# A change to a kernel

A Trainium2 kernel in Tile. Each change is traced through the code before it is run; then its result is given, and at the end why.

## The kernel

This version passes the check below. Parts that the changes do not touch are left out, as marked.

~~~python
from contextlib import ExitStack
import concourse.bass as bass
import concourse.tile as tile
from concourse import mybir
from concourse.masks import make_identity
from concourse._compat import with_exitstack
F32 = mybir.dt.float32
AF = mybir.ActivationFunctionType
ALU = mybir.AluOpType
# ... lines 10 to 34 stand in the diff
    x, cond = a["x"], a["ctx_768"]
    w = {k[len("L0_xattn_"):]: v for k, v in a.items() if k.startswith("L0_xattn_")}
    B, S, D = x.shape
    T, DC = cond.shape[1:]
    DA = w["sa_wq"].shape[1]
    DF = w["ff_w2"].shape[0]
    DH = 64
    NPAIR = DA // (2 * DH)
    HP = NPAIR // 2
    NT = S // P
    GT = 4
    NG = NT // GT
    NC = D // P
    CC = DC // 2
    KP = T // 2
    KB = 32
    NB = -(-T // KB)
    VC = 2 * P
    HB = 512
    QG = 2 * KB
    QH = S // 2
    GH = QH // QG
    NK = HB // KB
# ... lines 58 to 74 stand in the diff
            t = const.tile([P, GT, D], F32, tag=f"x{b}{g}", name=f"x{b}{g}")
            nc.sync.dma_start(
                out=t, in_=x[b, g * GT * P:(g + 1) * GT * P, :].rearrange("(t p) d -> p t d", p=P)
            )
# ... lines 79 to 85 stand in the diff
        nc.scalar.dma_start(out=rows[r:r + k, :], in_=w[n].rearrange("(r p) -> r p", p=P))
# ... lines 87 to 96 stand in the diff
        nc.sync.dma_start(out=t, in_=src.rearrange("(c p) f -> p c f", p=p))
        return t
    def load_slice(name, c0, n, p):
        return load_rows(wpool, name[3:], f"{name}_{c0}", w[name][:, c0:c0 + n], p)
    wsl, wo = {}, {}
    def load_pair(kind, pr):
        p = P if kind == "sa" else CC
        wsl[kind, pr, "q"] = load_slice(kind + "_wq", pr * P, P, P)
        wsl[kind, pr, "k"] = load_slice(kind + "_wk", pr * P, P, p)
        if kind == "sa":
            wsl[kind, pr, "v"] = load_slice(kind + "_wv", pr * P, P, p)
        elif pr % 2 == 0:
            wsl[kind, pr, "v"] = load_slice(kind + "_wv", pr * P, VC, p)
    def load_out(kind):
        wo[kind] = load_rows(const, "wo", kind + "_wo", w[kind + "_wo"], P)
    load_pair("sa", 0)
    load_pair("sa", 1)
    load_out("sa")
    ident = const.tile([P, P], F32, tag="ident", name="ident")
    make_identity(nc, ident)
    eps = const.tile([P, 1], F32, tag="eps", name="eps")
    nc.gpsimd.memset(eps, EPS)
    cols = const.tile([P, n_rows], F32, tag="cols", name="cols")
    pt = mm_tile("p_rows")
    nc.tensor.transpose(pt[:, :n_rows], rows, ident[:n_rows, :n_rows])
    nc.vector.tensor_copy(cols, pt[:, :n_rows])
    hT, vs, qk, oT = {}, {}, {}, {}
    def norm_pieces(kind, b):
        ln, bo = {"sa": ("ln1", "sa_bo"), "ca": ("ln2", "ca_bo"), "ff": ("ln3", "ff_b2")}[kind]
        g0, b0 = row_of[ln + "_g"], row_of[ln + "_b"]
        st = {}
        def stats(t):
            if t == 0:
                st["mv"] = small.tile([P, NT, 2], F32, tag="mv", name=f"mv_{ln}_{b}")
            s6 = small.tile([P, 6], F32, tag="st", name=f"st_{ln}_{b}_{t}")
            nc.vector.bn_stats(s6, xt[b, t // GT][:, t % GT, :])
            nc.vector.bn_aggr(st["mv"][:, t, :], s6)
        def deviations():
            std = small.tile([P, NT], F32, tag="std", name=f"std_{ln}_{b}")
            nc.scalar.activation(std, st["mv"][:, :, 1], AF.Sqrt, bias=eps)
            st["rstd"] = small.tile([P, NT], F32, tag="rstd", name=f"rstd_{ln}_{b}")
            nc.vector.reciprocal(st["rstd"], std)
            st["off"] = small.tile([P, NT], F32, tag="off", name=f"off_{ln}_{b}")
            nc.vector.scalar_tensor_tensor(
                st["off"], st["mv"][:, :, 0], -1.0, st["rstd"], op0=ALU.mult, op1=ALU.mult
            )
            st["hT"] = p2.tile([P, NC, S], F32, tag="hT", name=f"hT_{ln}_{b}")
            hT[kind, b] = st["hT"]
# ... lines 145 to 151 stand in the diff
                    st["xn"][:, i, :], xg[:, i, :], AF.Identity,
                    bias=st["off"][:, t:t + 1], scale=st["rstd"][:, t:t + 1],
                )
        def turn(g, c):
            xg, xn = xt[b, g], st["xn"]
            if c == 0:
                nc.gpsimd.tensor_tensor(
                    xg, xg, bias[bo].unsqueeze(1).to_broadcast([P, GT, D]), ALU.add
                )
            ph = mm_tile(f"ph_{ln}_{b}_{g}_{c}")
            for i in range(GT):
# ... lines 163 to 169 stand in the diff
        pieces = [lambda t=t: stats(t) for t in range(NT)] + [deviations]
        for g in range(NG):
            pieces += [lambda g=g, i0=i0: normalize(g, i0) for i0 in range(0, GT, 2)]
            pieces += [lambda g=g, c=c: turn(g, c) for c in range(NC)]
        return pieces
    def project_half(dst, name, wt, h, n, mul=None):
        pq = mm_tile(f"p{name}_{n}")
        for c in range(NC):
            nc.tensor.matmul(
                pq, lhsT=wt[:, c, :], rhs=h[:, c, n * HB:(n + 1) * HB],
                start=(c == 0), stop=(c == NC - 1),
            )
        if mul is None:
            dk = dst.rearrange("p (h n j) -> p n h j", h=2, j=KB)[:, n * NK // 2:(n + 1) * NK // 2]
            return lambda: nc.scalar.copy(dk, pq.rearrange("p (n h j) -> p n h j", h=2, j=KB))
        return lambda: nc.scalar.activation(dst[:, n * HB:(n + 1) * HB], pq, AF.Copy, scale=mul)
    def project_self_values(v, wt, h, b, pr, n):
        pv = mm_tile(f"pv_sa{b}_{pr}_{n}")
# ... lines 188 to 194 left out
        own = slice(n * GT, (n + 1) * GT)
        def store():
            nc.scalar.copy(v[:, own, 0, :], pv.rearrange("p (t d) -> p t d", d=P))
            nc.sync.dma_start(out=v[:QG, own, 1, :], in_=v[QG:, own, 0, :])
            nc.sync.dma_start(out=v[QG:, own, 1, :], in_=v[:QG, own, 0, :])
        return store
    def self_pieces(b, pr):
        t = {}
        def start():
# ... lines 204 to 210 stand in the diff
                start()
            return project_half(t["q"], f"q_sa{b}_{pr}", wsl["sa", pr, "q"], t["h"], n, scale)
        def k(n):
            return project_half(t["k"], f"k_sa{b}_{pr}", wsl["sa", pr, "k"], t["h"], n)
        def v(n):
            return project_self_values(t["v"], wsl["sa", pr, "v"], t["h"], b, pr, n)
        return [lambda f=f, n=n: f(n) for f in (q, k, v) for n in range(2)]
    def out_piece(kind, b, half, t):
        o = oT[kind, b, half]
        py = mm_tile(f"py_{kind}{b}_{half}_{t}")
        for i in range(HP):
            nc.tensor.matmul(
                py[:, :D], lhsT=o[:, i, t * P:(t + 1) * P], rhs=wo[kind][:, half * HP + i, :],
                start=(i == 0), stop=(i == HP - 1),
            )
        xs = xt[b, t // GT][:, t % GT, :]
        def add():
            nc.vector.tensor_tensor(xs, py[:, :D], xs, ALU.add)
        add.adds = True
        return add
    def scores(u, q, k, g):
        sc = ps_s.tile([P, 2, HB], F32, tag="s", name=f"s_{u}")
        for a4 in range(4):
            a2, h = divmod(a4, 2)
            for j in range(2):
                r = slice(j * DH, (j + 1) * DH)
                c = g * QG + a2 * KB
                nc.tensor.matmul(
                    sc[a4 * KB:(a4 + 1) * KB, j, :], lhsT=q[r, c:c + KB],
                    rhs=k[r, h * HB:(h + 1) * HB], start=True, stop=True,
                    tile_position=(j * DH, a4 * KB),
# ... lines 242 to 248 stand in the diff
                accum_out=st[:, 0, 1, i, j:j + 1],
            )
        return pr
    def exchange(st):
        for a4 in range(4):
            o4 = a4 ^ 1
            nc.sync.dma_start(
                out=st[a4 * KB:(a4 + 1) * KB, 1], in_=st[o4 * KB:(o4 + 1) * KB, 0]
            )
    def join(u, st):
        dd = small.tile([P, 2, 4], F32, tag="dd", name=f"dd_{u}")
        neg = st[:, :, 0].rearrange("p s i j -> p s (i j)")
# ... lines 261 to 263 left out
        ee = small.tile([P, 2, 4], F32, tag="ee", name=f"ee_{u}")
# ... lines 265 to 267 left out
        den = small.tile([P, 4], F32, tag="den", name=f"den_{u}")
        nc.gpsimd.tensor_tensor(den, zz[:, 0, :], zz[:, 1, :], ALU.add)
        return ee, den
    def weigh(po, v, pT, t):
        for e in range(2):
            for a2 in range(2):
                r = slice(a2 * QG, (a2 + 1) * QG)
                n = 2 * t + (e ^ a2)
                for j in range(2):
                    nc.tensor.matmul(
                        po[a2][j * DH:(j + 1) * DH, :QH // 2],
                        lhsT=v[r, t, e, j * DH:(j + 1) * DH], rhs=pT[r, j * NK + n, :],
# ... lines 280 to 458 stand in the diff
                nc.tensor.matmul(
# ... lines 460 to 619 stand in the diff
    "L0_xattn_ln3_g", "L0_xattn_ln3_b",
    "L0_xattn_sa_wq", "L0_xattn_sa_wk", "L0_xattn_sa_wv", "L0_xattn_sa_wo", "L0_xattn_sa_bo",
    "L0_xattn_ca_wq", "L0_xattn_ca_wk", "L0_xattn_ca_wv", "L0_xattn_ca_wo", "L0_xattn_ca_bo",
    "L0_xattn_ff_w1", "L0_xattn_ff_b1", "L0_xattn_ff_w2", "L0_xattn_ff_b2",
]
def kernel(**inputs):
    import numpy as _np
    import concourse.bacc as _bacc
    from concourse.bass_utils import run_bass_kernel_spmd as _run
# ... lines 629 to 642 left out
~~~

## The check

Each version is built for the chip and then run in the instruction-level simulator with its race detector on. The run must end, and the outputs must be finite and agree with the reference within bounds. A version can fail by a data race, a semaphore race, a deadlock, NaN or inf, wrong values, a read of memory that it has not written, or a refusal by the build. The simulator fills memory that was never written with NaN and refuses most reads of bytes that still belong to an earlier tile. Tile gives a tile its slot at its first write; tiles of one tag take their slots in the order in which the code first writes them, while other ready work may be reordered; a deadlock over slots is found when the kernel is built. The race detector takes semaphore waits and drains, with what follows from them, as order. Queue order serves between TensorE's matmuls and transposes, except in the row-tile case below; on another engine it does not order a compute instruction's write after an earlier compute instruction's read, whatever the distance. It also counts as data races, when nothing orders them, two engines on one PSUM bank and 32-partition quadrant, reads included; two matmuls from different row tiles of one tiling mode into one bank and quadrant; and two Pool instructions in which different Q7 cores both read or both write the same 16 partitions, the cores being counted from each operand's start partition. A wait on an engine's compute instruction covers its earlier compute instructions. Most reads of SBUF or PSUM bytes last written under another tensor's name are refused, padding included.

## Change 1, to the kernel above

~~~diff
--- before.py
+++ after.py
@@ -10,25 +10,6 @@
 AX = mybir.AxisListType
 P = 128
 EPS = 1e-5
-class Pipeline:
-    def __init__(self):
-        self.now = 0
-        self.waiting = []
-    def later(self, steps, fn):
-        self.waiting.append((self.now + steps, fn))
-    def step(self, fn):
-        fn()
-        self.now += 1
-        self._run()
-    def _run(self):
-        due = [w for w in self.waiting if w[0] <= self.now]
-        self.waiting = [w for w in self.waiting if w[0] > self.now]
-        for _, fn in due:
-            fn()
-    def drain(self):
-        while self.waiting:
-            self.now += 1
-            self._run()
 @with_exitstack
 def tile_transformer_block(ctx: ExitStack, tc: tile.TileContext, a: dict, out: bass.AP):
     nc = tc.nc
@@ -58,17 +39,22 @@
     TG = HB // T
     NF = DF // P
     SH = GH // 2
+    TF = 2
     LAG = SH // 2
     scale = DH ** -0.5
     const = ctx.enter_context(tc.tile_pool(name="const", bufs=1))
     wpool = ctx.enter_context(tc.tile_pool(name="w", bufs=2))
     p2 = ctx.enter_context(tc.tile_pool(name="p2", bufs=2))
     small = ctx.enter_context(tc.tile_pool(name="small", bufs=4))
+    pt_ = ctx.enter_context(tc.tile_pool(name="pt", bufs=2))
+    pp_ = ctx.enter_context(tc.tile_pool(name="pp", bufs=6))
     ps_s = ctx.enter_context(tc.tile_pool(name="ps_s", bufs=2, space=bass.MemoryType.PSUM))
-    ps_m = ctx.enter_context(tc.tile_pool(name="ps_m", bufs=4, space=bass.MemoryType.PSUM))
-    pools = {}
+    ps_m = ctx.enter_context(tc.tile_pool(name="ps_m", bufs=2, space=bass.MemoryType.PSUM))
+    ps_o = ctx.enter_context(tc.tile_pool(name="ps_o", bufs=2, space=bass.MemoryType.PSUM))
     def mm_tile(name):
         return ps_m.tile([P, HB], F32, tag="mm", name=name)
+    def sum_tile(name):
+        return ps_o.tile([P, HB], F32, tag="po", name=name)
     xt = {}
     for b in range(B):
         for g in range(NG):
@@ -79,7 +65,7 @@
             xt[b, g] = t
     names = ["ln1_g", "ln1_b", "ln2_g", "ln2_b", "ln3_g", "ln3_b", "ff_b1"]
     n_rows = sum(w[n].shape[0] // P for n in names)
-    rows = const.tile([n_rows, P], F32, tag="rows", name="rows")
+    rows = pp_.tile([n_rows, P], F32, tag="P", name="rows")
     row_of, r = {}, 0
     for n in names:
         k = w[n].shape[0] // P
@@ -87,10 +73,11 @@
         row_of[n] = r
         r += k
     bias = {}
-    for n in ("sa_bo", "ca_bo", "ff_b2"):
-        t = const.tile([P, D], F32, tag=n, name=n)
-        nc.scalar.dma_start(out=t, in_=w[n].partition_broadcast(P))
-        bias[n] = t
+    def load_bias(n):
+        bias[n] = p2.tile([P, D], F32, tag="bias", name=n)
+        nc.scalar.dma_start(out=bias[n], in_=w[n].partition_broadcast(P))
+    load_bias("sa_bo")
+    load_bias("ca_bo")
     def load_rows(pool, tag, name, src, p):
         c = src.shape[0] // p
         t = pool.tile([p, c, src.shape[1]], F32, tag=tag, name=name)
@@ -145,7 +132,7 @@
         def normalize(g, i0):
             xg = xt[b, g]
             if i0 == 0:
-                st["xn"] = pools["p"].tile([P, GT, D], F32, tag="P", name=f"xn_{ln}_{b}_{g}")
+                st["xn"] = pp_.tile([P, GT, D], F32, tag="P", name=f"xn_{ln}_{b}_{g}")
             for i in range(i0, i0 + 2):
                 t = g * GT + i
                 nc.scalar.activation(
@@ -163,7 +150,7 @@
                 nc.tensor.transpose(
                     ph[:, i * P:(i + 1) * P], xn[:, i, c * P:(c + 1) * P], ident
                 )
-            nc.scalar.activation(
+            return lambda: nc.scalar.activation(
                 st["hT"][:, c, g * GT * P:(g + 1) * GT * P], ph, AF.Identity,
                 bias=cols[:, b0 + c:b0 + c + 1], scale=cols[:, g0 + c:g0 + c + 1],
             )
@@ -204,7 +191,7 @@
             t["h"] = hT["sa", b]
             t["q"] = p2.tile([P, S], F32, tag="QT", name=f"q_sa{b}_{pr}")
             t["k"] = p2.tile([P, S], F32, tag="KT", name=f"k_sa{b}_{pr}")
-            t["v"] = pools["sa"].tile([P, NT, 2, P], F32, tag="V", name=f"v_sa{b}_{pr}")
+            t["v"] = pt_.tile([P, NT, 2, P], F32, tag="V", name=f"v_sa{b}_{pr}")
             qk["sa", b, pr] = (t["q"], t["k"], t["v"])
         def q(n):
             if n == 0:
@@ -242,7 +229,7 @@
                 )
         return sc
     def exponents(u, sc, st, i):
-        pr = pools["p"].tile([P, 2, HB], F32, tag="P", name=f"p_{u}")
+        pr = pp_.tile([P, 2, HB], F32, tag="P", name=f"p_{u}")
         for j in range(2):
             nc.scalar.activation(
                 pr[:, j, :], sc[:, j, :], AF.Exp, bias=st[:, 0, 0, i, j:j + 1],
@@ -280,179 +267,181 @@
                         start=(t == 0 and e == 0), stop=(t == NT - 1 and e == 1),
                         tile_position=(a2 * QG, j * DH),
                     )
-    def self_attention():
-        units = [(b, pr) for b in range(B) for pr in range(NPAIR)]
-        slots = 2 * SH * len(units)
-        work, side = [], []
-        stores, adds, joins, groups = [], [], [], []
-        halves = {}
-        def run(piece):
-            s = piece()
-            if s is not None:
-                (adds if getattr(s, "adds", False) else stores).append(s)
-        def scale_groups(u, st, members):
-            ee, den = join(u, st)
-            def reciprocals():
-                rd = small.tile([P, 4], F32, tag="rd", name=f"rd_{u}")
-                nc.vector.reciprocal(rd, den)
-                for i, pr in enumerate(members):
-                    for j in range(2):
-                        c = 2 * i + j
-                        nc.gpsimd.tensor_scalar(
-                            pr[:, j, :], pr[:, j, :], rd[:, c:c + 1], ee[:, 0, c:c + 1],
-                            op0=ALU.mult, op1=ALU.mult,
-                        )
-                    groups.append(pr)
-            return reciprocals
-        def turn_groups(p):
-            h, g = divmod(p, SH)
-            if g == 0:
-                halves[h] = pools["sa"].tile([P, 2 * NK, QH // 2], F32, tag="pT", name=f"pT_{h}")
+    work, side = [], []
+    stores, adds = [], []
+    def run(piece):
+        done = piece()
+        if done is not None:
+            (adds if getattr(done, "adds", False) else stores).append(done)
+    def flush(queue):
+        for fn in queue:
+            fn()
+        queue.clear()
+    def run_work(n):
+        for _ in range(min(n, len(work))):
+            run(work.pop(0))
+    def run_side(n):
+        for _ in range(min(n, len(side))):
+            run(side.pop(0))
+    def out_pieces(kind, b, half, tiles):
+        work.extend(lambda t=t: out_piece(kind, b, half, t) for t in tiles)
+    units = [(b, pr) for b in range(B) for pr in range(NPAIR)]
+    NU = len(units)
+    SA = 2 * SH * NU
+    joins, groups, halves = [], [], {}
+    def scale_groups(u, st, members):
+        ee, den = join(u, st)
+        def reciprocals():
+            rd = small.tile([P, 4], F32, tag="rd", name=f"rd_{u}")
+            nc.vector.reciprocal(rd, den)
+            for i, pr in enumerate(members):
+                for j in range(2):
+                    c = 2 * i + j
+                    nc.gpsimd.tensor_scalar(
+                        pr[:, j, :], pr[:, j, :], rd[:, c:c + 1], ee[:, 0, c:c + 1],
+                        op0=ALU.mult, op1=ALU.mult,
+                    )
+                groups.append(pr)
+        return reciprocals
+    def turn_groups(p):
+        h, g = divmod(p, SH)
+        if g == 0:
+            halves[h] = pt_.tile([P, 2 * NK, QH // 2], F32, tag="pT", name=f"pT_{h}")
+        for i in range(2):
+            c = (2 * g + i) * KB
+            nc.vector.transpose(
+                halves[h][:, :, c:c + KB], groups.pop(0).rearrange("p j (n k) -> p (j n) k", k=KB)
+            )
+    def self_values(h, part):
+        b, pr = units[h // 2]
+        if part == 0:
+            halves[h, "po"] = [sum_tile(f"po_{h}_{a2}") for a2 in range(2)]
+            if pr % HP == 0 and h % 2 == 0:
+                oT["sa", b, pr // HP] = pt_.tile([P, HP, S], F32, tag="oT", name=f"o_sa{b}_{pr}")
+        po = halves[h, "po"]
+        for t in range(NT // 2 * part, NT // 2 * (part + 1)):
+            weigh(po, qk["sa", b, pr][2], halves[h], t)
+        if part == 0:
+            return None
+        dst = oT["sa", b, pr // HP][:, pr % HP, (h % 2) * QH:(h % 2 + 1) * QH]
+        def store():
+            for a2 in range(2):
+                nc.scalar.copy(
+                    dst.rearrange("p (g a i) -> p g a i", a=2, i=KB)[:, :, a2, :],
+                    po[a2][:, :QH // 2].rearrange("p (g i) -> p g i", i=KB),
+                )
+        return store
+    def self_first(p):
+        b, pr = units[p // (2 * SH)]
+        g = p % (2 * SH)
+        q, k, _ = qk["sa", b, pr]
+        st = small.tile([P, 2, 2, 2, 2], F32, tag="st8", name=f"st_{p}")
+        sc = [scores(f"{p}_{i}", q, k, 2 * g + i) for i in range(2)]
+        for i in range(2):
+            nc.vector.tensor_reduce(st[:, 0, 0, i, :], sc[i], AX.X, ALU.max, negate=True)
+        def then():
+            members = [exponents(f"{p}_{i}", sc[i], st, i) for i in range(2)]
+            late = scale_groups(*joins.pop(0)) if joins else None
+            exchange(st)
+            joins.append((p, st, members))
+            return late
+        return then
+    def self_beside(ui):
+        if ui + 2 < NU:
+            load_pair("sa", units[ui + 2][1])
+        else:
+            load_pair("ca", ui + 2 - NU)
+        if ui + 1 < NU:
+            work.extend(self_pieces(*units[ui + 1]))
+        else:
+            work.extend(cross_pieces(*units[0]))
+        if ui >= HP:
+            ob, oh = divmod((ui - HP) // HP, 2)
+            t0 = (ui % HP) * 2
+            out_pieces("sa", ob, oh, (t0, t0 + 1))
+        if ui == 1:
+            side.extend(norm_pieces("sa", 1))
+        if ui == NPAIR:
+            side.extend(context_pieces())
+        if ui == NPAIR + HP:
+            side.extend(norm_pieces("ca", 0))
+    def self_drain(p):
+        late = scale_groups(*joins.pop(0)) if joins else None
+        if p - LAG < SA:
+            turn_groups(p - LAG)
+        if late:
+            late()
+        h, hg = divmod(p, SH)
+        if hg >= LAG and h - 1 < 2 * NU:
+            run(lambda: self_values(h - 1, hg - LAG))
+    CG = [(t, min(TG, NT - t)) for t in range(0, NT, TG)]
+    CA = len(CG) * NU
+    ctxT = const.tile([CC, 2, B * T], F32, tag="ctxT", name="ctxT")
+    crossed, pTc = {}, {}
+    def context_pieces():
+        t = {}
+        def load(b):
+            t[b] = pp_.tile([KP, 2, DC], F32, tag="P", name=f"cn{b}")
+            nc.sync.dma_start(out=t[b], in_=cond[b].rearrange("(t p) d -> p t d", p=KP))
+        def turn(b, c):
+            pc = mm_tile(f"pc{b}{c}")
             for i in range(2):
-                c = (2 * g + i) * KB
-                nc.vector.transpose(
-                    halves[h][:, :, c:c + KB], groups.pop(0).rearrange("p j (n k) -> p (j n) k", k=KB)
-                )
-        def value_piece(h, part):
-            b, pr = units[h // 2]
-            if part == 0:
-                halves[h, "po"] = [mm_tile(f"po_{h}_{a2}") for a2 in range(2)]
-                if pr % HP == 0 and h % 2 == 0:
-                    oT["sa", b, pr // HP] = pools["sa"].tile(
-                        [P, HP, S], F32, tag="oT", name=f"o_sa{b}_{pr // HP}"
-                    )
-            po = halves[h, "po"]
-            for t in range(NT // 2 * part, NT // 2 * (part + 1)):
-                weigh(po, qk["sa", b, pr][2], halves[h], t)
-            if part == 0:
-                return None
-            dst = oT["sa", b, pr // HP][:, pr % HP, (h % 2) * QH:(h % 2 + 1) * QH]
-            def store():
-                for a2 in range(2):
-                    nc.scalar.copy(
-                        dst.rearrange("p (g a i) -> p g a i", a=2, i=KB)[:, :, a2, :],
-                        po[a2][:, :QH // 2].rearrange("p (g i) -> p g i", i=KB),
-                    )
-            return store
-        def beside(ui):
-            if ui + 2 < len(units):
-                load_pair("sa", units[ui + 2][1])
-            if ui + 1 < len(units):
-                nb, npr = units[ui + 1]
-                work.extend(self_pieces(nb, npr))
-            if ui >= HP:
-                ob, oh = divmod((ui - HP) // HP, 2)
-                t0 = (ui % HP) * 2
-                work.extend(lambda t=t: out_piece("sa", ob, oh, t) for t in (t0, t0 + 1))
-            if ui == 1:
-                side.extend(norm_pieces("sa", 1))
-            if ui == NPAIR + HP:
-                side.extend(norm_pieces("ca", 0))
-        with tc.manual_schedule():
-            for p in range(slots + SH + 1):
-                ui, g = divmod(p, 2 * SH)
-                h, hg = divmod(p, SH)
-                more = p < slots
-                late = None
-                if more:
-                    b, pr = units[ui]
-                    if g == 0:
-                        beside(ui)
-                    q, k, _ = qk["sa", b, pr]
-                    st = small.tile([P, 2, 2, 2, 2], F32, tag="st8", name=f"st_{p}")
-                    sc = [scores(f"{p}_{i}", q, k, 2 * g + i) for i in range(2)]
-                    for i in range(2):
-                        nc.vector.tensor_reduce(
-                            st[:, 0, 0, i, :], sc[i], AX.X, ALU.max, negate=True
-                        )
-                for store in stores:
-                    store()
-                stores.clear()
-                if more:
-                    members = [exponents(f"{p}_{i}", sc[i], st, i) for i in range(2)]
-                if joins:
-                    late = scale_groups(*joins.pop(0))
-                if more:
-                    exchange(st)
-                    joins.append((p, st, members))
-                if 0 <= p - LAG < slots:
-                    turn_groups(p - LAG)
-                for add in adds:
-                    add()
-                adds.clear()
-                if late:
-                    late()
-                if hg >= LAG:
-                    if 0 <= h - 1 < 2 * len(units):
-                        run(lambda: value_piece(h - 1, hg - LAG))
-                else:
-                    for _ in range(2):
-                        if work:
-                            run(work.pop(0))
-                if side:
-                    run(side.pop(0))
-        for t in range(NT):
-            out_piece("sa", B - 1, 1, t)()
-        for piece in norm_pieces("ca", B - 1):
-            piece()
-    flip = [0]
-    def evacuate(dst, src):
-        flip[0] ^= 1
-        if flip[0]:
-            nc.scalar.copy(dst, src)
-        else:
-            nc.vector.tensor_copy(dst, src)
-    def load_context():
-        ctxT = pools["c"].tile([CC, 2, B * T], F32, tag="ctxT", name="ctxT")
-        for b in range(B):
-            cn = pools["p"].tile([KP, 2, DC], F32, tag="P", name=f"cn{b}")
-            nc.scalar.dma_start(out=cn, in_=cond[b].rearrange("(t p) d -> p t d", p=KP))
-            for c in range(2):
-                pc = mm_tile(f"pc{b}{c}")
-                for t in range(2):
-                    nc.tensor.transpose(
-                        pc[:CC, t * KP:(t + 1) * KP], cn[:, t, c * CC:(c + 1) * CC],
-                        ident[:KP, :KP],
-                    )
-                evacuate(ctxT[:, c, b * T:(b + 1) * T], pc[:CC, :T])
-        return ctxT
-    def project_values(b, n, ctxT):
-        v = pools["c"].tile([P, NB, VC], F32, tag="V", name=f"v_ca{b}_{n}")
-        nc.gpsimd.memset(v[:, NB - 1, :], 0.0)
-        for t in range(0, T, P):
-            m = min(P, T - t)
-            vn = pools["c"].tile([P, VC], F32, tag="vn", name=f"vn{b}_{n}_{t}")
-            pv = mm_tile(f"pv_ca{b}_{t}_{n}")
+                nc.tensor.transpose(
+                    pc[:CC, i * KP:(i + 1) * KP], t[b][:, i, c * CC:(c + 1) * CC], ident[:KP, :KP]
+                )
+            return lambda: nc.scalar.copy(ctxT[:, c, b * T:(b + 1) * T], pc[:CC, :T])
+        return [f for b in range(B) for f in (
+            lambda b=b: load(b), lambda: None, lambda b=b: turn(b, 0), lambda b=b: turn(b, 1))]
+    def cross_pieces(b, pr):
+        t = {}
+        def q(n):
+            if n == 0:
+                t["q"] = p2.tile([P, S], F32, tag="QT", name=f"q_ca{b}_{pr}")
+                t["k"] = p2.tile([P, T], F32, tag="KT", name=f"k_ca{b}_{pr}")
+                if pr % 2 == 0:
+                    vs["ca", b] = pt_.tile([P, NB, VC], F32, tag="V", name=f"v_ca{b}_{pr}")
+                    nc.gpsimd.memset(vs["ca", b][:, NB - 1, :], 0.0)
+                qk["ca", b, pr] = (t["q"], t["k"], vs["ca", b], pr % 2 * P)
+            return project_half(t["q"], f"q_ca{b}_{pr}", wsl["ca", pr, "q"], hT["ca", b], n, scale)
+        def keys(n, pk):
             for c in range(2):
                 nc.tensor.matmul(
-                    pv[:m, :VC], lhsT=ctxT[:, c, b * T + t:b * T + t + m],
-                    rhs=wsl["ca", 2 * n, "v"][:, c, :], start=(c == 0), stop=(c == 1),
-                )
-            evacuate(vn[:m, :], pv[:m, :VC])
-            for k in range(0, m, KB):
-                r = min(KB, m - k)
-                for a4 in range(P // KB):
-                    nc.sync.dma_start(
-                        out=v[a4 * KB:a4 * KB + r, (t + k) // KB, :], in_=vn[k:k + r, :]
-                    )
-        return v
-    def project_cross(b, pr, ctxT):
-        q = p2.tile([P, S], F32, tag="QT", name=f"q_ca{b}_{pr}")
-        for n in range(S // HB):
-            project_half(q, f"q_ca{b}_{pr}", wsl["ca", pr, "q"], hT["ca", b], n, scale)()
-        k = p2.tile([P, T], F32, tag="KT", name=f"k_ca{b}_{pr}")
-        pk = mm_tile(f"pk_ca{b}_{pr}")
-        for c in range(2):
-            nc.tensor.matmul(
-                pk[:, :T], lhsT=wsl["ca", pr, "k"][:, c, :],
-                rhs=ctxT[:, c, b * T:(b + 1) * T], start=(c == 0), stop=(c == 1),
-            )
-        evacuate(k, pk[:, :T])
-        if pr % 2 == 0:
-            vs["ca", b] = project_values(b, pr // 2, ctxT)
-        qk["ca", b, pr] = (q, k, vs["ca", b], pr % 2 * P)
-    def cross_softmax(u, q, k, t0, nt):
-        sc = ps_s.tile([P, 2, HB], F32, tag="s", name=f"sc_{u}")
+                    pk[:, n:n + T], lhsT=wsl["ca", pr, "k"][:, c, :],
+                    rhs=ctxT[:, c, b * T:(b + 1) * T], start=(c == 0), stop=(c == 1),
+                )
+            return lambda: nc.scalar.copy(t["k"], pk[:, n:n + T])
+        def values(t0, pv):
+            v = vs["ca", b]
+            m = min(P, T - t0)
+            for c in range(2):
+                nc.tensor.matmul(
+                    pv[:m, :VC], lhsT=ctxT[:, c, b * T + t0:b * T + t0 + m],
+                    rhs=wsl["ca", pr, "v"][:, c, :], start=(c == 0), stop=(c == 1),
+                )
+            def store():
+                vn = pp_.tile([P, VC], F32, tag="P", name=f"vn{b}_{pr}_{t0}")
+                nc.scalar.copy(vn[:m, :], pv[:m, :VC])
+                for k in range(0, m, KB):
+                    r = min(KB, m - k)
+                    for a4 in range(P // KB):
+                        nc.sync.dma_start(
+                            out=v[a4 * KB:a4 * KB + r, (t0 + k) // KB, :], in_=vn[k:k + r, :]
+                        )
+            return store
+        def first():
+            pk = mm_tile(f"pk_ca{b}_{pr}")
+            todo = [values(0, pk)] if pr % 2 == 0 else []
+            todo.append(keys(VC, pk))
+            return lambda: [fn() for fn in todo]
+        def second():
+            return values(P, mm_tile(f"pv_ca{b}_{pr}"))
+        return [lambda: q(0), lambda: q(1), first] + ([second] if pr % 2 == 0 else [])
+    def cross_first(c):
+        ui, n = divmod(c, len(CG))
+        b, pr = units[ui]
+        t0, nt = CG[n]
+        q, k, _, _ = qk["ca", b, pr]
+        sc = ps_s.tile([P, 2, HB], F32, tag="s", name=f"sc_{c}")
         for i in range(nt):
             for j in range(2):
                 r = slice(j * DH, (j + 1) * DH)
@@ -460,160 +449,220 @@
                     sc[:, j, i * T:(i + 1) * T], lhsT=q[r, (t0 + i) * P:(t0 + i + 1) * P],
                     rhs=k[r, :], start=True, stop=True,
                 )
-        neg = small.tile([P, 2, TG], F32, tag="neg", name=f"neg_{u}")
+        neg = small.tile([P, 2, TG], F32, tag="neg", name=f"neg_{c}")
         nc.vector.tensor_reduce(
             neg[:, :, :nt], sc[:, :, :nt * T].rearrange("p j (i k) -> p j i k", k=T), AX.X, ALU.max,
             negate=True,
         )
-        pr = pools["p"].tile([P, 2, TG, NB * KB], F32, tag="P", name=f"p_{u}")
-        nc.gpsimd.memset(pr[:, :, :, T:], 0.0)
-        den = small.tile([P, 2, TG], F32, tag="den", name=f"den_{u}")
-        for j in range(2):
-            for i in range(nt):
-                nc.scalar.activation(
-                    pr[:, j, i, :T], sc[:, j, i * T:(i + 1) * T], AF.Exp,
-                    bias=neg[:, j, i:i + 1], accum_out=den[:, j, i:i + 1],
-                )
-        rden = small.tile([P, 2, TG], F32, tag="rden", name=f"rden_{u}")
-        nc.vector.reciprocal(rden[:, :, :nt], den[:, :, :nt])
-        for j in range(2):
-            for i in range(nt):
-                nc.gpsimd.tensor_scalar(
-                    pr[:, j, i, :T], pr[:, j, i, :T], rden[:, j, i:i + 1], 1.0,
-                    op0=ALU.mult, op1=ALU.mult,
-                )
-        return pr
-    def cross_transpose(pr, pT, t0, nt):
+        def then():
+            pr_ = pp_.tile([P, 2, TG, NB * KB], F32, tag="P", name=f"p_{c}")
+            nc.gpsimd.memset(pr_[:, :, :, T:], 0.0)
+            den = small.tile([P, 2, TG], F32, tag="den", name=f"den_{c}")
+            for j in range(2):
+                for i in range(nt):
+                    nc.scalar.activation(
+                        pr_[:, j, i, :T], sc[:, j, i * T:(i + 1) * T], AF.Exp,
+                        bias=neg[:, j, i:i + 1], accum_out=den[:, j, i:i + 1],
+                    )
+            def late():
+                rden = small.tile([P, 2, TG], F32, tag="rden", name=f"rden_{c}")
+                nc.vector.reciprocal(rden[:, :, :nt], den[:, :, :nt])
+                for j in range(2):
+                    for i in range(nt):
+                        nc.gpsimd.tensor_scalar(
+                            pr_[:, j, i, :T], pr_[:, j, i, :T], rden[:, j, i:i + 1], 1.0,
+                            op0=ALU.mult, op1=ALU.mult,
+                        )
+                crossed[c] = pr_
+            return late
+        return then
+    def cross_turn(c):
+        ui, n = divmod(c, len(CG))
+        t0, nt = CG[n]
+        pr_ = crossed.pop(c)
         for j in range(2):
             nc.vector.transpose(
-                pT[:, j, :, t0 * KB:(t0 + nt) * KB].rearrange("p n (i q) -> p i n q", q=KB),
-                pr[:, j, :nt, :].rearrange("p i (n k) -> p i n k", k=KB),
-            )
-    def cross_values(u, pT, v, v0, dst):
-        po = [mm_tile(f"po_{u}_{a4}") for a4 in range(P // KB)]
+                pTc["ring"][:, ui % 3, j, :, t0 * KB:(t0 + nt) * KB].rearrange(
+                    "p n (i q) -> p i n q", q=KB),
+                pr_[:, j, :nt, :].rearrange("p i (n k) -> p i n k", k=KB),
+            )
+    def cross_values(ui, part):
+        b, pr = units[ui]
+        _, _, v, v0 = qk["ca", b, pr]
+        if part == 0 and pr % HP == 0:
+            oT["ca", b, pr // HP] = pt_.tile([P, HP, S], F32, tag="oT", name=f"o_ca{b}_{pr}")
+        quarters = (2 * part, 2 * part + 1)
+        po = {a4: sum_tile(f"poc_{ui}_{a4}") for a4 in quarters}
         for n in range(NB):
-            for a4 in range(P // KB):
+            for a4 in quarters:
                 r = slice(a4 * KB, (a4 + 1) * KB)
                 for j in range(2):
                     nc.tensor.matmul(
                         po[a4][j * DH:(j + 1) * DH, :NT * KB],
-                        lhsT=v[r, n, v0 + j * DH:v0 + (j + 1) * DH], rhs=pT[r, j, n, :],
-                        start=(n == 0), stop=(n == NB - 1),
+                        lhsT=v[r, n, v0 + j * DH:v0 + (j + 1) * DH],
+                        rhs=pTc["ring"][r, ui % 3, j, n, :], start=(n == 0), stop=(n == NB - 1),
                         tile_position=(a4 * KB, j * DH),
                     )
-        for a4 in range(P // KB):
-            for half in range(2):
-                evacuate(
-                    dst[half].rearrange("p (t a q) -> p t a q", a=P // KB, q=KB)[:, :, a4, :],
-                    po[a4][:, half * GT * KB:(half + 1) * GT * KB].rearrange(
-                        "p (t q) -> p t q", q=KB),
-                )
-    def cross_out(b, g):
-        for i in range(GT):
-            py = mm_tile(f"py_ca{b}_{g}_{i}")
-            for pr in range(NPAIR):
+        dst = oT["ca", b, pr // HP][:, pr % HP, :].rearrange(
+            "p (t a q) -> p t a q", a=P // KB, q=KB)
+        def store():
+            for a4 in quarters:
+                nc.vector.tensor_copy(
+                    dst[:, :, a4, :], po[a4][:, :NT * KB].rearrange("p (t q) -> p t q", q=KB)
+                )
+        return store
+    def cross_beside(ui):
+        if ui + 2 < NU:
+            load_pair("ca", units[ui + 2][1])
+        if ui + 1 < NU:
+            work.extend(cross_pieces(*units[ui + 1]))
+        if ui in (2, 3):
+            out_pieces("sa", B - 1, 1, range((ui - 2) * GT, (ui - 1) * GT))
+        if ui == 4:
+            load_out("ca")
+            side.extend(norm_pieces("ca", B - 1))
+        if ui > HP:
+            ob, oh = divmod((ui - HP - 1) // HP, 2)
+            t0 = ((ui - HP - 1) % HP) * 2
+            out_pieces("ca", ob, oh, (t0, t0 + 1))
+        if ui == NPAIR + HP + 1:
+            side.extend(norm_pieces("ff", 0))
+    def cross_drain(c):
+        n = c - 2
+        if 0 <= n < CA:
+            cross_turn(n)
+    def cross_weigh(c):
+        for part in range(2):
+            ui, n = divmod(c - len(CG) - 2 - part, len(CG))
+            if n == 0 and 0 <= ui < NU:
+                run(lambda: cross_values(ui, part))
+    NBL = NT // TF
+    FF = B * NBL * NF
+    gated, sums = [], {}
+    def load_gated():
+        wf = pt_.tile([P, 2 * NK, QH // 2], F32, tag="pT", name="wf").rearrange("p a b -> p (a b)")
+        n1 = NC * 2 * DF
+        w1 = wf[:, :n1].rearrange("p (c f) -> p c f", c=NC)
+        w2 = wf[:, n1:n1 + NF * D].rearrange("p (f d) -> p f d", f=NF)
+        for c in range(NC):
+            nc.sync.dma_start(out=w1[:, c, :], in_=w["ff_w1"][c * P:(c + 1) * P, :])
+        nc.sync.dma_start(out=w2, in_=w["ff_w2"].rearrange("(f p) d -> p f d", p=P))
+        return w1, w2
+    def gate_slot(k):
+        blk, f = divmod(k, NF)
+        b, t0 = divmod(blk * TF, NT)
+        b1 = row_of["ff_b1"]
+        h = hT["ff", b]
+        if f == 0:
+            sums[blk, "u"] = pt_.tile([P, NF, TF * P], F32, tag="V", name=f"u{blk}")
+        pa = ps_s.tile([P, 2, HB], F32, tag="s", name=f"pa{k}")
+        for half in (1, 0):
+            for c in range(NC):
                 nc.tensor.matmul(
-                    py[:, :D], lhsT=oT["ca", b, g][:, pr, i * P:(i + 1) * P], rhs=wo["ca"][:, pr, :],
-                    start=(pr == 0), stop=(pr == NPAIR - 1),
-                )
-            xs = xt[b, g][:, i, :]
-            nc.vector.tensor_tensor(xs, py[:, :D], xs, ALU.add)
-    def cross_attention():
-        pipe = Pipeline()
-        ctxT = load_context()
-        units = [(b, pr) for b in range(B) for pr in range(NPAIR)]
-        def prepare(ui):
-            b, pr = units[ui]
-            project_cross(b, pr, ctxT)
-            if ui + 1 < len(units):
-                load_pair("ca", units[ui + 1][1])
-        def finish(b):
-            for g in range(NG):
-                cross_out(b, g)
-            for piece in norm_pieces("ff", b):
-                piece()
-        prepare(0)
-        for ui, (b, pr) in enumerate(units):
-            q, k, v, v0 = qk.pop(("ca", b, pr))
-            if pr == 0:
-                for g in range(NG):
-                    oT["ca", b, g] = pools["c"].tile(
-                        [P, NPAIR, GT * P], F32, tag="oT", name=f"o_ca{b}_{g}"
-                    )
-            pT = pools["c"].tile([P, 2, NB, NT * KB], F32, tag="pT", name=f"pT_ca{b}_{pr}")
-            groups = [(t, min(TG, NT - t)) for t in range(0, NT, TG)]
-            for n, (t0, nt) in enumerate(groups):
-                u = f"ca{b}_{pr}_{t0}"
-                last = n == len(groups) - 1
-                if last and ui + 1 < len(units):
-                    prepare(ui + 1)
-                def step(u=u, t0=t0, nt=nt, last=last, q=q, k=k, v=v, v0=v0, pT=pT, b=b, pr=pr):
-                    probs = cross_softmax(u, q, k, t0, nt)
-                    pipe.later(1, lambda: cross_transpose(probs, pT, t0, nt))
-                    if last:
-                        dst = [oT["ca", b, g][:, pr, :] for g in range(NG)]
-                        pipe.later(2, lambda: cross_values(u, pT, v, v0, dst))
-                pipe.step(step)
-            if ui == 0:
-                load_out("ca")
-                pools["w1"] = [
-                    load_rows(pools["c"], f"w1_{c}", f"ff_w1_{c}", w["ff_w1"][c * P:(c + 1) * P, :], P)
-                    for c in range(NC)
-                ]
-                pools["w2"] = load_rows(pools["c"], "w2", "ff_w2", w["ff_w2"], P)
-            if pr == NPAIR - 1:
-                pipe.later(3, lambda b=b: finish(b))
-        pipe.drain()
-    def feed_forward():
-        b1 = row_of["ff_b1"]
-        w1, w2 = pools["w1"], pools["w2"]
-        for b in range(B):
-            h = hT["ff", b]
-            for g in range(NG):
-                uT = pools["c"].tile([P, NF, GT * P], F32, tag="oT", name=f"u{b}_{g}")
-                tok = slice(g * GT * P, (g + 1) * GT * P)
-                for f in range(NF):
-                    pa = ps_s.tile([P, 2, HB], F32, tag="s", name=f"pa{b}_{g}_{f}")
-                    for half in (1, 0):
-                        for c in range(NC):
-                            nc.tensor.matmul(
-                                pa[:, half, :],
-                                lhsT=w1[c][:, 0, half * DF + f * P:half * DF + (f + 1) * P],
-                                rhs=h[:, c, tok], start=(c == 0), stop=(c == NC - 1),
-                            )
-                    gate = pools["p"].tile([P, HB], F32, tag="P", name=f"gate{b}_{g}_{f}")
-                    nc.scalar.activation(
-                        gate, pa[:, 1, :], AF.Gelu, bias=cols[:, b1 + NF + f:b1 + NF + f + 1]
-                    )
-                    nc.vector.scalar_tensor_tensor(
-                        uT[:, f, :], pa[:, 0, :], cols[:, b1 + f:b1 + f + 1], gate,
-                        op0=ALU.add, op1=ALU.mult,
-                    )
-                for i in range(GT):
-                    py = mm_tile(f"pf{b}_{g}_{i}")
-                    for f in range(NF):
-                        nc.tensor.matmul(
-                            py[:, :D], lhsT=uT[:, f, i * P:(i + 1) * P], rhs=w2[:, f, :],
-                            start=(f == 0), stop=(f == NF - 1),
-                        )
-                    xs = xt[b, g][:, i, :]
-                    nc.vector.tensor_tensor(xs, py[:, :D], xs, ALU.add)
-                nc.sync.dma_start(
-                    out=out[b, tok, :].rearrange("(t p) d -> p t d", p=P), in_=xt[b, g]
-                )
-    with tc.tile_pool(name="sa", bufs=2) as sa, tc.tile_pool(name="pa", bufs=6) as pa_:
-        pools["sa"], pools["p"] = sa, pa_
+                    pa[:, half, :TF * P],
+                    lhsT=w1[:, c, half * DF + f * P:half * DF + (f + 1) * P],
+                    rhs=h[:, c, t0 * P:(t0 + TF) * P], start=(c == 0), stop=(c == NC - 1),
+                )
+        gate = pp_.tile([P, TF * P], F32, tag="P", name=f"gate{k}")
+        nc.scalar.activation(
+            gate, pa[:, 1, :TF * P], AF.Gelu, bias=cols[:, b1 + NF + f:b1 + NF + f + 1]
+        )
+        nc.vector.scalar_tensor_tensor(
+            sums[blk, "u"][:, f, :], pa[:, 0, :TF * P], cols[:, b1 + f:b1 + f + 1], gate,
+            op0=ALU.add, op1=ALU.mult,
+        )
+        gated.append(k)
+    def sum_slot():
+        k = gated.pop(0)
+        blk, f = divmod(k, NF)
+        b, t0 = divmod(blk * TF, NT)
+        if f == 0:
+            sums[blk] = [sum_tile(f"pf{blk}_{i}") for i in range(TF)]
+        for i in range(TF):
+            nc.tensor.matmul(
+                sums[blk][i][:, :D], lhsT=sums[blk, "u"][:, f, i * P:(i + 1) * P], rhs=w2[:, f, :],
+                start=(f == 0), stop=(f == NF - 1),
+            )
+        if f < NF - 1:
+            return None
+        def store():
+            for i in range(TF):
+                t = t0 + i
+                xs = xt[b, t // GT][:, t % GT, :]
+                nc.vector.tensor_tensor(xs, sums[blk][i][:, :D], xs, ALU.add)
+            t = t0 % GT
+            nc.sync.dma_start(
+                out=out[b, t0 * P:(t0 + TF) * P, :].rearrange("(t p) d -> p t d", p=P),
+                in_=xt[b, t0 // GT][:, t:t + TF, :],
+            )
+        return store
+    with tc.manual_schedule():
         for piece in norm_pieces("sa", 0):
-            piece()
-        for piece in self_pieces(0, 0):
-            piece()()
-        self_attention()
-        load_pair("ca", 0)
-    with tc.tile_pool(name="c", bufs=2, reuse_waits="tile") as pc_, tc.tile_pool(
-            name="pc", bufs=5, reuse_waits="tile") as pp_:
-        pools["c"], pools["p"] = pc_, pp_
-        cross_attention()
-        feed_forward()
+            run(piece)
+            flush(stores)
+        first = self_pieces(*units[0])
+        for piece in first[:4]:
+            run(piece)
+            flush(stores)
+        work.extend(first[4:])
+        for p in range(SA):
+            if p % (2 * SH) == 0:
+                self_beside(p // (2 * SH))
+            then = self_first(p)
+            flush(stores)
+            late = then()
+            if p >= LAG:
+                turn_groups(p - LAG)
+            flush(adds)
+            if late:
+                late()
+            h, hg = divmod(p, SH)
+            if hg < LAG:
+                run_work(2)
+            elif h > 0:
+                run(lambda: self_values(h - 1, hg - LAG))
+            run_side(1)
+        for c in range(CA):
+            if c == 0:
+                pTc["ring"] = pt_.tile(
+                    [P, 2 * NK, QH // 2], F32, tag="pT", name="pT_ca"
+                ).rearrange("p a b -> p (a b)")[:, :3 * 2 * NB * NT * KB].rearrange(
+                    "p (u j n q) -> p u j n q", u=3, j=2, n=NB)
+            if c == SH + LAG:
+                w1, w2 = load_gated()
+                load_bias("ff_b2")
+            if c % len(CG) == 0:
+                cross_beside(c // len(CG))
+            then = cross_first(c)
+            flush(stores)
+            late = then()
+            if c <= SH:
+                self_drain(SA + c)
+            cross_drain(c)
+            flush(adds)
+            late()
+            cross_weigh(c)
+            run_work(2)
+            run_side(2)
+        for k in range(FF):
+            c = CA + k
+            gate_slot(k)
+            flush(stores)
+            if k == 3 * len(CG):
+                side.extend(norm_pieces("ff", B - 1))
+            cross_drain(c)
+            flush(adds)
+            cross_weigh(c)
+            if k == len(CG) + 2:
+                out_pieces("ca", B - 1, 1, range(NT))
+            if k >= len(CG) + 2:
+                for _ in range(min(2, len(gated) - 1)):
+                    run(sum_slot)
+            run_work(2)
+            run_side(1)
+        while gated:
+            run(sum_slot)
+            flush(stores)
 _INS = [
     "x", "ctx_768",
     "L0_xattn_ln1_g", "L0_xattn_ln1_b", "L0_xattn_ln2_g", "L0_xattn_ln2_b",
~~~

### Trace

1. The diff, hunk by hunk.
- `Pipeline` is removed.
- New are `TF = 2`, SBUF pools `pt_` (bufs 2) and `pp_` (bufs 6) for the whole kernel, `ps_m` cut from 4 to 2, and `ps_o` (2, tag "po").
- `rows` moves to tag "P". The biases move to `p2` tag "bias" (2 slots for 3 tiles).
- `xn` and `pr` move to `pp_`, and the self `V` to `pt_`. The evacuation in `turn` is deferred.
- The self, cross and gated phases become slot functions with shared `work`, `side`, `stores` and `adds`. The cross `pT` becomes a 3-deep ring in one "pT" tile, and the gated weights take the other "pT" slot.
- One `manual_schedule` runs three loops of SA, CA and FF trips.

2. Shapes. The sizes are not printed, so they are inferred.
- k spans `2*HB`, so S=1024, NT=8, NG=2, QH=512, GH=8, SH=4, LAG=2, NK=16.
- The self out pieces run 2 tiles per unit over HP units for 8 tiles, so HP=4, NPAIR=8. With B=2, NU=16 and SA=128.
- `values(0)` and `values(P)` imply 128<T≤256. The ring needs `3*2*NB*256` ≤ 8192, so NB=5, T≤160, TG=3. CG=[(0,3),(3,3),(6,2)] and CA=48.
- `xn` of `GT*D` beside `pr` of 1024 suggests D=256, NC=2. NF is not printed.

3. PSUM space. `ps_s` takes 2×2 banks, `ps_m` 2 and `ps_o` 2, which is 8 of 8.

4. SBUF per partition, in KiB.
- `const`: x 16, wo 8, ctxT up to 2.5, ident and cols about 0.6.
- `wpool`: about 8. `p2`: hT 16, QT 8, KT 8, bias 2. `small`: about 2.
- `pt_`: V 16, pT 64, oT 32. `pp_`: 6 × max(4096, 2·3·160·4=3840) B = 24.
- The total is about 207 against roughly 208 usable. The fixed tags give 16384+8192+16384+8192+8192+2048+16384+65536+32768+24576 = 198656 B of about 208 KiB.
- That leaves about 14,200 B for ctxT, wpool, ident, cols and small, estimated at 13 KiB. DC, T and NF are unknown, so this stays open as a possible refusal.

5. Are two "mm" slots enough in the self loop?
- `run_work(2)` runs at hg=0,1 and `run_side(1)` on every trip, so one trip can write three mm tiles.
- The third tile's matmul waits for whichever reader of the first two tiles frees its slot first. A store runs on ScalarE at `flush(stores)`, before the exponents of the next trip and with no need of later TensorE work, so it releases.
- An add is different: it runs on VectorE at `flush(adds)`, after the next trip's `tensor_reduce`, which needs that trip's scores on TensorE, queued behind the blocked matmul. A cycle needs out pieces as the first two of three.
- Per unit, `work` holds six projections and then 2 out pieces, consumed at g=0,1,4,5. The out pieces fall at g=5.

6. Does a side piece with an mm tile fall on g=5?
- `norm_pieces` has 8 stats (0–7), deviations (8), normalize (9,10), turn (11,12), normalize (13,14), turn (15,16).
- For ui=1, piece i runs at p=8+i. Turns come at p=19,20,23,24, which is g=3,4,7,0, and no out pieces exist before ui=4.
- For ui=12 they come at p=107,108,111,112, again g=3,4,7,0. At g=4 and g=0 the three tiles are two projections and a turn, released by ScalarE stores.
- The context turns at ui=8 are pieces 2,3,6,7, so g=2,3,6,7. At g=6 the first turn waits for the add of the first out piece of g=5. That add is flushed in trip g=6 after scores issued earlier, so it completes.
- At ui=15, `work` is four cross pieces and 2 out pieces, done by g=4, with `side` empty. The self loop holds.

7. The cross loop runs `run_work(2)` and `run_side(2)` on every trip. Even target units have 4 pieces, odd ones 3.
- ui=0 and ui=1 consume 3 and 4 pieces with no backlog.
- ui=2 (c=6–8) adds 3+4=7 and consumes 6. ui=3 (c=9–11) has 1+4+4=9 and consumes 6, leaving three sa out pieces.
- At c=12 `cross_beside(4)` appends 3 pieces and calls `load_out("ca")`. Out pieces 5 and 6 run at c=12 and piece 7 at c=13. They read `wo[kind]` when called, with kind "sa", which still names the old tile.
- The `const` tag "wo" has one slot. The ca load is written at c=12 on the sync queue and waits for the sa readers at c=12 and c=13. Those matmuls need only oT, mm slots and the adds.
- Is TensorE before that point waiting on a sync DMA behind the load? At c=13 the order is out piece 7, then q(0) of unit 5, whose weights were loaded at ui=3. The vn DMAs of unit 4's `second` were flushed at c=12 after the load, and their first reader is `cross_values(4)` at c=17. No cycle forms here.

8. Side pieces in the cross loop, two per trip.
- `norm_pieces("ca", 1)` starts at c=12. Pieces (0,1) run at c=12, (10,11) at c=17, (12,13) at c=18, (14,15) at c=19 and (16) at c=20. Turns fall at c=17,18,19,20.
- Stats of tile t against the sa adds: t0,t1 run at c=12. Tiles 6,7 run at c=15, after the add of tile 7 at c=14. Tiles 4,5 run at c=14, after the add of tile 5 at c=13, so the order is right.
- ui=4 has 6 pieces in c=12–14, with no backlog. ui=5 (c=15–17) has `cross_pieces` for pr=6, 4 pieces, plus `out_pieces("ca", ob, oh, (t0, t0 + 1))` since 5>HP. So c=15 runs q0,q1, c=16 runs first and second, and c=17 runs both out pieces.

9. Trip c=17 in full. `run_work(2)` writes `py` for t=0 and `py` for t=1, filling both "mm" slots. `run_side(2)` then runs normalize and `turn(0, 0)`, which calls `ph = mm_tile(...)` and issues `nc.tensor.transpose` into it.
- That transpose needs the slot of the first `py`, freed only by its `add`, a `nc.vector.tensor_tensor` issued at `flush(adds)` in trip 18.
- Trip 18 begins with `cross_first(18)`: score matmuls on TensorE behind the transpose, then `nc.vector.tensor_reduce` on them, ahead of the add on VectorE.
- The Trainium skill, "PSUM — Partial Sum Buffer", states that the VectorE queue is strict FIFO and that matmuls start and complete in program order.
- The transpose waits for the add, the add sits behind the reduce, the reduce waits for the scores, and the scores sit behind the transpose. With the traced order kept under `manual_schedule`, this is a cycle over slots. The definition of `manual_schedule` is not printed. Were ready work free to move, the scores could pass the transpose.

10. Remaining places, briefly.
- In `first()`, values write columns 0–255 and keys 256 to 256+T of one bank. Each group finishes before the next `start`, which clears bits and not data.
- Each row tile in `cross_values` has its own `sum_tile`.
- The ring write at c=2 waits for the pT half freed by `self_values` at that stage, whose inputs are already issued.

11. Ranking. An SBUF refusal is possible, since step 4 lands near the limit, but it rests on unprinted sizes. The mm-slot cycle at c=17 follows from the printed order given the inferred HP=4, TG=3 and NC=2. The forecast is a deadlock found at build.

Verdict before the run: it deadlocks (chance of passing: 24 in 100).

### Result

The version deadlocked.

~~~text
DeadlockException: Deadlock detected!
Tile v_ca0_0_9185 (needed by I-9186, InstMemset from kernel.py::403) is waiting for a slot of tag 'V' of pool 'pt' (bufs=2); all of that tag's slots are held by v_sa1_6_7962, v_sa1_7_8590.
Tile s_123_0_9362 (needed by I-9363, InstMatmult from kernel.py::225) is waiting for a slot of tag 's' of pool 'ps_s' (bufs=2); all of that tag's slots are held by s_122_0_9253, s_122_1_9262.
If the tiles on a line above must be live at the same time, raise bufs= for their tag or give some of them another tag.
  line 688, in kernel: with tile.TileContext(nc) as tc:
~~~

## Trying a fix

Message: `v_ca0_0`'s memset lacks a "V" slot; `s_123_0` lacks an "s" slot, held by trip 122. In unit 15, `q(0)` issues that memset at p=120, but `v_sa1_6` is read until `self_values(29, 1)` at p=123. Pool work behind the memset stalls, likely including left-out inputs of `join`'s exponent, hence ScalarE, trip 122's exponents and scores 123 ahead of that reader. The change's piece order did this; self V waits until p=124. The repair allocates V in `first`, after the out pieces, so at p=124. Other printed slips: step 9's mm cycle at c=17 and again at c=45; unit 5's keys, run at c=14, are stored after `cross_first(15)` reads them; ca batch 1, half 0, tiles 6 and 7 are never queued, since ui stops at 15.

~~~diff
--- before.py
+++ after.py
@@ -354,10 +354,10 @@
         if ui + 1 < NU:
             work.extend(self_pieces(*units[ui + 1]))
-        else:
-            work.extend(cross_pieces(*units[0]))
         if ui >= HP:
             ob, oh = divmod((ui - HP) // HP, 2)
             t0 = (ui % HP) * 2
             out_pieces("sa", ob, oh, (t0, t0 + 1))
+        if ui + 1 == NU:
+            work.extend(cross_pieces(*units[0]))
         if ui == 1:
             side.extend(norm_pieces("sa", 1))
@@ -399,8 +399,4 @@
                 t["q"] = p2.tile([P, S], F32, tag="QT", name=f"q_ca{b}_{pr}")
                 t["k"] = p2.tile([P, T], F32, tag="KT", name=f"k_ca{b}_{pr}")
-                if pr % 2 == 0:
-                    vs["ca", b] = pt_.tile([P, NB, VC], F32, tag="V", name=f"v_ca{b}_{pr}")
-                    nc.gpsimd.memset(vs["ca", b][:, NB - 1, :], 0.0)
-                qk["ca", b, pr] = (t["q"], t["k"], vs["ca", b], pr % 2 * P)
             return project_half(t["q"], f"q_ca{b}_{pr}", wsl["ca", pr, "q"], hT["ca", b], n, scale)
         def keys(n, pk):
@@ -430,4 +426,8 @@
             return store
         def first():
+            if pr % 2 == 0:
+                vs["ca", b] = pt_.tile([P, NB, VC], F32, tag="V", name=f"v_ca{b}_{pr}")
+                nc.gpsimd.memset(vs["ca", b][:, NB - 1, :], 0.0)
+            qk["ca", b, pr] = (t["q"], t["k"], vs["ca", b], pr % 2 * P)
             pk = mm_tile(f"pk_ca{b}_{pr}")
             todo = [values(0, pk)] if pr % 2 == 0 else []
@@ -516,5 +516,5 @@
             load_pair("ca", units[ui + 2][1])
         if ui + 1 < NU:
-            work.extend(cross_pieces(*units[ui + 1]))
+            work[:0] = cross_pieces(*units[ui + 1])
         if ui in (2, 3):
             out_pieces("sa", B - 1, 1, range((ui - 2) * GT, (ui - 1) * GT))
@@ -526,4 +526,6 @@
             t0 = ((ui - HP - 1) % HP) * 2
             out_pieces("ca", ob, oh, (t0, t0 + 1))
+        if ui == NU - 1:
+            out_pieces("ca", B - 1, 0, (NT - 2, NT - 1))
         if ui == NPAIR + HP + 1:
             side.extend(norm_pieces("ff", 0))
@@ -643,6 +645,6 @@
             late()
             cross_weigh(c)
+            run_side(2)
             run_work(2)
-            run_side(2)
         for k in range(FF):
             c = CA + k
~~~

V is now written at p=124, one trip after its old reader. A turn precedes two out pieces, so the third mm tile waits only for a ScalarE store. Unit 5's keys are stored at c=14, and the last sa adds still precede their statistics at c=15. The two missing out pieces run at c=46. No tile is added. SBUF space, the left-out lines of `join`, and the odd-NF case of two sum slots in one trip remain risks. Chance of passing: 66 in 100.

The patched version passed the check.

The pass confirms that the patched set clears the deadlock; no hunk ran alone, and nothing ran on a chip. It cures the fault for the check, giving up some lead of cross projections at ui=15. Moving only the V writes past p=123 is another place. `join`'s left-out inputs were a guess. "self V waits until p=124" is wrong: unit 15's ran at p=116. "No tile is added" misses the two new out pieces' mm tiles.

## Why change 1 failed

Under a manual order, a first write that waits for a slot holds all work behind it on its engine; the Trainium skill, "PSUM — Partial Sum Buffer", gives these queues as strict FIFO. Printed lines close the cycle: `den` at p=121 is Pool work, VectorE's `reciprocal` in `late()` needs it, and trip 122's reduce follows. Without that reduce trip 122's exponents cannot run, so `s_123_0` gets no slot, and the last read of `v_sa1_6`, in `self_values(29, 1)`, stands behind those scores on TensorE. Before the change, cross `V` sat in pool "c", apart from the self tiles.

On a chip. The build stops while the instructions are being ordered, so no program exists and nothing reaches a chip.

The trace in hindsight. The outcome was reached by a wrong cause. Step 11 blamed the "mm" cycle at c=17, while the message stops at tag "V" near p=120–123. Step 6 is false: "The self loop holds". No step counted "V" slots. Step 10 also places the release of the ring's slot wrongly: the ring needs the slot of half 30, which `self_values(30, 1)` reads last at p=127, before c=0; what runs at c=2 is `self_values(31, 0)`. The c=17 cycle of step 9 recounts correctly, but no run tested it alone; the patched version runs the turn before the out pieces there. Steps 7 and 8 followed the piece order without asking whether unit 5's keys are stored before `cross_first(15)`, and no step counted the ca out pieces. Steps 2 and 4 rested on inferred sizes. The names `v_sa1_7` and `s_123_0` agree with NPAIR=8. No space refusal is reported.

To carry over. When tiles of two phases are merged into one pool tag under a manual order, find for every tag the trip of each new tile's first write, a memset included, and the trip of the last reader of the tile whose slot it needs. If the write comes first, check what queues behind it on its engine.
